# A change to a kernel

A Trainium2 kernel in raw Bass. Each change is traced through the code before it is run; then its result is given, and at the end why.

## The inputs

From the reference program:

~~~python
kernel_name = 'mk_adaln_d2_jaxref_r8_ff32f7'
~~~

The reference program's inputs, by name, type and shape:

~~~text
L0_attn_x: float32 [1, 1024, 512]
L0_attn_Wq: float32 [512, 512]
L0_attn_Wk: float32 [128, 512]
L0_attn_Wv: float32 [128, 512]
L0_attn_Wo: float32 [512, 512]
L0_ffn_gate_w: float32 [512, 8]
L0_ffn_up_w: float32 [512, 1024]
L0_ffn_down_w: float32 [1024, 512]
L0_ffn_fc1_w: float32 [512, 256]
L0_ffn_fc2_w: float32 [256, 512]
L0_ffn_expert_w: float32 [256, 256]
L0_ffn_ln_gamma: float32 [512]
L0_ffn_ln_beta: float32 [512]
L0_c: float32 [1, 512]
L0_wmod: float32 [512, 3072]
L1_attn_w_down: float32 [128, 512]
L1_attn_b_down: float32 [128]
L1_attn_w_up: float32 [512, 128]
L1_attn_b_up: float32 [512]
L1_attn_gate1: float32 []
L1_attn_hy_in_w: float32 [552, 128]
L1_attn_hy_conv_w: float32 [288, 1, 7]
L1_attn_hy_conv_b: float32 [288]
L1_attn_hy_dt_bias: float32 [4]
L1_attn_hy_A_log: float32 [4]
L1_attn_hy_D: float32 [4]
L1_attn_hy_fcD_w: float32 [4, 256]
L1_attn_hy_norm_w: float32 [256]
L1_attn_hy_out_w: float32 [128, 256]
L1_ffn_w1: float32 [1376, 512]
L1_ffn_w3: float32 [1376, 512]
L1_ffn_w2: float32 [512, 1376]
L1_ffn_lora_A1: float32 [16, 512]
L1_ffn_lora_B1: float32 [1376, 16]
L1_ffn_lora_A3: float32 [16, 512]
L1_ffn_lora_B3: float32 [1376, 16]
L1_ffn_lora_A2: float32 [16, 1376]
L1_ffn_lora_B2: float32 [512, 16]
L1_c: float32 [1, 512]
L1_wmod: float32 [512, 3072]
~~~

## The kernel

This version passes the check below. Parts that the changes do not touch are left out, as marked.

~~~python
from contextlib import ExitStack
import concourse.bass as bass
from concourse import mybir
F32 = mybir.dt.float32
F32R = mybir.dt.float32r
BF16 = mybir.dt.bfloat16
ALU = mybir.AluOpType
ACT = mybir.ActivationFunctionType
AXX = mybir.AxisListType.X
P = 128
T = 1024
D = 512
NT = T // P
KC = D // P
HALF = T // 2
NKV, G, DH = 8, 4, 16
# ... lines 17 to 29 left out
HT_W, ACT_W, WR_W = 0, 8192, 8192 + 22528
# ... lines 31 to 35 left out
HT_B = SB0
ACT_B = SB0 + 4 * ACT_W
WR_B = SB0 + 4 * WR_W
class Order:
    def __init__(self):
        self.n = 0
        self.at = {}
    def add(self, name):
        assert name not in self.at, name
        self.at[name] = (self.n, 0)
# ... lines 46 to 50 left out
    def before(self, name, turn=0):
        base, per = self.at[name]
        return base + turn * per if per else base
class Banks:
    def __init__(self):
        self.count = [0] * 8
        self.at = {}
        self.next = 0
    def add(self, name, bank=None):
        assert name not in self.at, name
# ... lines 61 to 63 left out
        self.at[name] = (bank, self.count[bank], 0)
        self.count[bank] += 1
    def loop(self, names, turns):
        start = list(self.count)
        mine = []
        for name in names:
            self.add(name)
            mine.append((name, *self.at[name][:2]))
# ... lines 72 to 76 left out
    def get(self, name, turn=0):
        b, c, per = self.at[name]
        return b, (c + turn * per if per else c)
# ... lines 80 to 84 left out
MIXER_POOL = list(MIXER)
# ... lines 86 to 88 left out
MIXER_POOL.remove(("out", 1, 1))
MIXER_POOL.insert(MIXER_POOL.index(("up", 1, 0)), ("out", 1, 1))
MIXER_POOL.remove(("ln", 0, 1))
# ... lines 92 to 94 left out
def plan():
# ... lines 96 to 100 left out
    for hf in range(2):
# ... lines 102 to 106 left out
    for hf in range(2):
        banks.add(("vT", hf))
    banks.attn = list(banks.count)
    banks.add("modT")
    for hf in range(2):
# ... lines 112 to 116 left out
    for t in range(NT):
# ... lines 118 to 120 left out
    for hf in range(2):
# ... lines 122 to 128 left out
    for hf in range(2):
        for m in range(2):
            banks.add(("eo", hf, m))
    for t in range(NT):
# ... lines 133 to 136 left out
    for kind, y, hf in MIXER:
# ... lines 138 to 163 left out
    for hf in range(2):
# ... lines 165 to 177 left out
    for hf in range(2):
# ... lines 179 to 196 left out
    pieces.add("hin")
    pieces.add("fcd")
    pieces.add("hout")
    pieces.add("wup")
    for c in range(3):
        pieces.add(("w13", c))
    pieces.loop([("w13", "L", 0), ("w13", "L", 1)], HC1 // 2 - 1)
    base = pieces.at[("w13", 0)][0]
    pieces.at[("w13", "even")] = (base + 2, 2)
    pieces.at[("w13", "last")] = (base + HC1 - 1, 0)
    for k in range(W2_PIECES):
        pieces.add(("w2", k))
    prods.loop([("up", j, hf) for j in range(2) for hf in range(2)], HC0 // 2)
    for hf in range(2):
        for j in range(2):
            prods.add(("g", "F", j, hf))
    prods.loop([("g", "L", j, hf) for j in range(2) for hf in range(2)], HC1 // 2 - 1)
    for hf in range(2):
        prods.add(("g", "E", 0, hf))
    return banks, pieces, prods
SUNITS = [(i, gp, kh) for i in range(NT) for gp in range(2) for kh in range(1 if i < 4 else 2)]
NS = len(SUNITS)
AHEAD = 6
CTX_AT = AHEAD + 2
def width(s):
    i, _, kh = SUNITS[s]
    return min(P * (i + 1), 512) if kh == 0 else P * (i - 3)
def slots_before(h, s=0):
    if isinstance(h, int) and h < 2:
        return h * (NS + 2) + s
    base = h * (NS + 4) - 4
    if s == "ctx":
        return base + CTX_AT
    return base + s + (2 if s >= CTX_AT else 0)
def ctx_at(n):
    if isinstance(n, int) and n >= NKV - 2:
        return slots_before(NKV) + 2 * (n - (NKV - 2))
    return slots_before(n + 2, "ctx")
def body_steps(nxt, nxt2, ctx):
    todo = []
    if nxt:
        for s in range(AHEAD, NS):
            if s == CTX_AT and ctx:
                todo.append(("ctx", -1, None, 1400))
            todo.append(("s", 1, s, 110 + 2 * width(s)))
        todo.append(("max", 1, None, 1600))
        todo.append(("mod", 1, None, 300))
    elif ctx:
        todo.append(("ctx", -1, None, 1400))
    if nxt2:
        todo += [("s", 2, s, 110 + 2 * width(s)) for s in range(AHEAD)]
# ... lines 248 to 272 stand in the diff
        cursor = [MISC_B]
        def at(name, shape, dt, offset=None):
            if offset is None:
                offset = cursor[0]
                size = 4 if dt in (F32, F32R) else 2
                for n in shape[1:]:
                    size *= n
                cursor[0] += (size + 31) // 32 * 32
            return nc.alloc_sbuf_tensor_at(name, shape, dt, offset=offset)
        def sem(name):
            return ctx.enter_context(nc.semaphore(name))
        AR = at("arena", [P, AR_WORDS], F32R, SB0)
        def ar(word, *dims):
            n = 1
            for d in dims:
                n *= d
            v = AR[:, word:word + n]
            if len(dims) == 2:
                v = v.rearrange("p (a b) -> p a b", b=dims[1])
            if len(dims) == 3:
                v = v.rearrange("p (a b c) -> p a b c", b=dims[1], c=dims[2])
            return v
        K = 256
        hT = [ar(HT_W, KC, T), ar(HT_W + KC * T, KC, T)]
        x = at("x", [P, NT, D], F32, X_B)
        xnb = at("xnb", [P, 4, D], F32, XN_B)
        raw = at("raw", [P, 2, 1024], F32, RAW_B)
        full = at("full", [P, 2, D], F32, FULL_B)
        Qst = at("Qst", [99, NKV, G, T], BF16, ACT_B)
        Kst = at("Kst", [99, NKV, T], BF16, ACT_B + 65536)
        vtok = at("vtok", [P, NT, P], F32, ACT_B + 81920)
        wq2 = at("wq2", [P, 1024], F32, ACT_B + 81920)
        vr = at("vr", [P, NT, 32], F32, ACT_B + 81920 + 4096)
        mt = at("mt", [32, 2, P], F32, ACT_B + 81920 + 5120)
        mparts = at("mparts", [32, 3, P], BF16, ACT_B + 81920 + 6144)
        maskb = at("maskb", [P, 2, P], BF16, ACT_B + 81920 + 7168)
        Wqkv = [ar(WR_W, KC, 768), ar(WR_W + 3072, KC, 768)]
        cosb = at("cosb", [P, T], F32, WR_B + 24 * 1024)
        sinb = at("sinb", [P, T], F32, WR_B + 28 * 1024)
        rsw = at("rsw", [P, 2, HALF], F32, WR_B + 32 * 1024)
        rq = [at(f"rq{k}", [P, HALF], F32, WR_B + b * 1024) for k, b in enumerate((36, 38, 46))]
        parts = [at(f"parts{k}", [P, 3, HALF], BF16, b)
# ... lines 315 to 326 stand in the diff
        u = [ar(ACT_W, HC0, T), ar(ACT_W + 32 * K, HC0, T)]
        lat = [ar(ACT_W + 64 * K, 2, T), ar(ACT_W + 72 * K, 2, T)]
        gg = at("gg", [P, D], F32, ACT_B + 80 * 1024)
        bb = at("bb", [P, D], F32, ACT_B + 82 * 1024)
        Wex = [ar(ACT_W + 84 * K, 2, LAT), ar(ACT_W + 86 * K, 2, LAT)]
        yb = at("yb", [P, 2, D], F32, ACT_B + 84 * 1024)
        gb0 = at("gb0", [P, D], F32, ACT_B + 40 * 1024)
        gb0t = at("gb0t", [P, D], F32, ACT_B + 42 * 1024)
        Wg = [ar(ACT_W + 60 * K, KC, NE), ar(ACT_W + 60 * K + 32, KC, NE)]
        lg = at("lg", [NE, T], F32, ACT_B + 56 * 1024)
# ... lines 337 to 343 stand in the diff
        xs = at("xs", [P, 2, T], F32, ACT_B + 12 * 1024)
        xsr = [ar(ACT_W + 20 * K, 2, T), ar(ACT_W + 28 * K, 2, T)]
        sz = at("sz", [P, 2, T], F32, ACT_B + 36 * 1024)
        yzr = [ar(ACT_W + 44 * K, 2, T), ar(ACT_W + 52 * K, 2, T)]
        sq = at("sq", [P, 2, T], F32, ACT_B + 60 * 1024)
        hob = [ar(ACT_W + 68 * K, T), ar(ACT_W + 72 * K, T)]
        hof = at("hof", [P, T], F32, ACT_B + 76 * 1024)
        yz = at("yz", [P, 2, T], F32, ACT_B + 80 * 1024)
        dg = at("dg", [P, 4, P], F32, WR_B + 8 * 1024)
        rb = at("rb", [P, HALF], F32, WR_B + 10 * 1024)
        Wdn = [ar(WR_W + 40 * K, KC, P), ar(WR_W + 42 * K, KC, P)]
        Whi = [ar(WR_W + 44 * K, 4, P), ar(WR_W + 46 * K, 4, P)]
        Wfd = [ar(WR_W, 2, 2, P), ar(WR_W + 2 * K, 2, 2, P)]
        Who = [ar(WR_W + 4 * K, 2, P), ar(WR_W + 5 * K, 2, P)]
        Wuo = [ar(WR_W + 12 * K, D), ar(WR_W + 14 * K, D)]
        rt = at("rt", [P, NT, D], F32, WR_B + 16 * 1024)
        Abc = at("Abc", [P, D], F32, WR_B + 32 * 1024)
        Bbc = at("Bbc", [P, D], F32, WR_B + 34 * 1024)
        t36 = at("t36", [P, D], F32, WR_B + 36 * 1024)
        t38 = at("t38", [P, D], F32, WR_B + 38 * 1024)
        gT = [ar(ACT_W, HC1, T), ar(ACT_W + 44 * K, HC1, T)]
        W13 = [[ar(WR_W + 16 * K * 0 + (8 * s) * K, 2, KC, P), ar(WR_W + (8 * s + 4) * K, 2, KC, P)] for s in range(2)]
        w2_at = [WR_W + (16 + 4 * k) * K for k in range(4)] + [WR_W + 4 * k * K for k in range(4)]
        w2_at += [HT_W + 4 * k * K for k in range(HC1 - 8)]
        W2 = [[ar(w, D), ar(w + 2 * K, D)] for w in w2_at]
        Ast = at("Ast", [LROWS, 2432], BF16, WR_B + 36 * 1024)
        Bst = at("Bst", [LROWS, 3328], BF16, WR_B + 36 * 1024 + 4864)
        gb1 = at("gb1", [P, D], F32, WR_B + 34 * 1024)
        gb1t = at("gb1t", [P, D], F32, WR_B + 32 * 1024)
        ident = at("ident", [P, P], F32)
        identb = at("identb", [P, P], BF16)
        sc32 = at("sc32", [P, KC, 2, 16], F32)
        cols = at("cols", [P, 18], F32)
        modc = at("modc", [P, 40], F32)
        mod0c = at("mod0c", [P, 8], F32)
        st = at("st", [P, 4, 6], F32)
        mv = at("mv", [P, 2, 4, 2], F32)
        ve = at("ve", [P, 4], F32)
        rs = at("rs", [P, 2, 4], F32)
        mh = at("mh", [P, 4], F32)
        hms = at("hms", [P, 4], F32)
        hrs = at("hrs", [P, 4], F32)
        yst = at("yst", [P, 2, 6], F32)
        ymv = at("ymv", [P, 2, 2], F32)
        yve = at("yve", [P, 2, 1], F32)
        yrs = at("yrs", [P, 2, 1], F32)
        sce = at("sce", [P, 9], F32)
        alf = at("alf", [P, 2], F32)
        mxp = at("mxp", [P, 2, G, NT], F32)
        nm = at("nm", [P, G * NT], F32)
        rec = at("rec", [P, 2, G, 4], F32)
        top = at("top", [P, NT, 8], F32)
        s2 = at("s2", [P, NT], F32)
        ones = at("ones", [P, P], F32)
        assert cursor[0] <= 229344, cursor[0]
        C_C, C_G, C_BD, C_CW, C_CB, C_D, C_NW = 0, 8, 9, 10, 12, 14, 16
        ps = ctx.enter_context(nc.psum_tensor("ps", [P, 8, 512], F32))
        qscr = nc.dram_tensor("q_parts", (3, DH, NKV, G, T), BF16, kind="Internal").ap()
        kscr = nc.dram_tensor("k_parts", (3, DH, NKV, T), BF16, kind="Internal").ap()
# ... lines 403 to 426 left out
        t_full, exp_done, pv_done = sem("scoresT_ready"), sem("exp_done"), sem("pv_done")
# ... lines 428 to 449 left out
        def filled(eng, job, turn=0):
            b, n = banks.get(job, turn)
            eng.wait_ge(full_b[b], n + 1)
            return b
        def evacuated(eng, job, turn=0):
            b, n = banks.get(job, turn)
            eng.wait_ge(read_b[b], n + 1)
        def bank_of(eng, job, turn=0):
            b, n = banks.get(job, turn)
            if not (isinstance(n, int) and n == 0):
# ... lines 460 to 474 left out
        class Chain:
# ... lines 476 to 491 left out
            def leave(self, turns):
                assert self.n - self.at == self.per, (self.n - self.at, self.per)
# ... lines 494 to 497 left out
        assert sum(n for _, n in Q_ROWS) == sum(K_ROWS) == 6
        block = ctx.enter_context(nc.Block())
        @block.sync
        def _(sp):
            def load_piece(name, src, cols_, turn=0):
                n = pieces.before(name, turn)
                s = piece_slot(name)
                if not (isinstance(n, int) and n < 2):
# ... lines 506 to 511 left out
            sp.dma_start(ident[:, :], a["ident"]).then_inc(ident_in, 16)
# ... lines 513 to 533 left out
            for k, (n0, n1) in enumerate(((0, 2), (2, NKV))):
# ... lines 535 to 540 left out
            b, n = banks.get(("qkv", 1, 5))
# ... lines 542 to 558 left out
            with sp.Fori(0, NKV - 3) as k:
                head_dmas(k + 2, True)
            head_dmas(NKV - 1, False)
            sp.wait_ge(modrow_out, 32 * NKV)
# ... lines 563 to 578 left out
            sp.wait_ge(s_read, ctx_at(NKV - 1) + 2)
# ... lines 580 to 589 left out
            filled(sp, ("routed", NT - 1))
# ... lines 591 to 614 left out
            sp.wait_ge(r_ready, NT)
# ... lines 616 to 622 left out
            for t in range(NT):
                evacuated(sp, ("down", t // 4, t % 4))
                sp.dma_start(out[t * P:(t + 1) * P, :], x[:, t, :]).then_inc(out_done, 16)
            sp.wait_ge(out_done, 16 * NT)
        @block.tensor
        def _(pe):
            def mm(outp, lhs, rhs, start, stop):
                return nc.tensor.matmul(outp, lhs, rhs, start=start, stop=stop, skip_group_check=True)
            def mm3(outp, lhs, rhs, start, stop):
                mm(outp, lhs[0], rhs[0], start, False)
                mm(outp, lhs[0], rhs[1], False, False)
                return mm(outp, lhs[1], rhs[0], False, stop)
            def hilo(pair, f):
                return f(pair[0]), f(pair[1])
            def ln_turn(L, hf):
                pe.wait_ge(ln_xn, 8 * L + 4 * hf + 4)
                for c in range(KC):
                    b = bank_of(pe, ("ln", L, hf, c))
                    for t in range(4):
                        last = nc.tensor.transpose(ps[:, b, t * P:(t + 1) * P], xnb[:, t, c * P:(c + 1) * P],
                                                   ident[:, :])
                    last.then_inc(full_b[b], 1)
            tok = [slice(0, HALF), slice(HALF, T)]
            def tl(t):
                return slice(t * P, (t + 1) * P)
# ... lines 648 to 650 left out
            for kc in range(KC):
                for q in range(4):
                    last = mm(ps[32 * q:32 * q + 32, b, 0:256], sc32[:, kc, :, :].rearrange("p l m -> p (l m)"), wm0[:, kc, 256 * q:256 * q + 256],
# ... lines 654 to 658 left out
            for k in range(2):
                last = nc.tensor.transpose(ps[:, b, k * P:(k + 1) * P], full[:, 0, k * P:(k + 1) * P], ident[:, :])
            last.then_inc(full_b[b], 1)
            ln_turn(0, 0)
            for hf in range(2):
                ln_split(pe, 0, hf)
                for m in range(6):
                    if hf == 0 and m == 0:
                        weights(pe, ("wqkv", 1))
                        pe.wait_ge(wq2_done, 1)
                    b = bank_of(pe, ("qkv", hf, m))
                    for kc in range(KC):
                        last = mm3(ps[:, b, :], hilo(Wqkv, lambda w: w[:, kc, m * P:(m + 1) * P]),
                                   hilo(hT, lambda h: h[:, kc, tok[hf]]), kc == 0, kc == KC - 1)
                    last.then_inc(full_b[b], 1)
                    if (hf, m) == (0, 0):
                        ln_turn(0, 1)
            for hf in range(2):
                evacuated(pe, ("qkv", hf, 5))
                b = bank_of(pe, ("vT", hf))
                for t in range(4):
                    last = nc.tensor.transpose(ps[:, b, tl(t)], full[:, hf, tl(t)], ident[:, :])
                last.then_inc(full_b[b], 1)
            def s_unit(h, s):
                slot = s % 2
                i, gp, kh = SUNITS[s]
                w = width(s)
                before = slots_before(h, s)
                if not isinstance(before, int) or before >= 2:
                    pe.wait_ge(s_read, before - 1)
                diag = kh == (0 if i < 4 else 1)
                for e in range(2):
                    o = ps[:, 2 * slot + e, :]
                    last = mm(o[:, 0:w], Qst[0:KROWS, bass.ds(h, 1), 2 * gp + e, i * P:(i + 1) * P]
                              .rearrange("p n t -> p (n t)"),
                              Kst[0:KROWS, bass.ds(h, 1), 512 * kh:512 * kh + w].rearrange("p n t -> p (n t)"),
                              True, not diag)
                    if diag:
                        last = mm(o[:, w - P:w], identb[:, :], maskb[:, 0, :], False, True)
                last.then_inc(s_full, 1)
            def max_turn(h):
                pe.wait_ge(s_read, slots_before(h, NS) - 1)
                pe.wait_ge(nm_ready, h + 1)
                nc.tensor.transpose(ps[0:32, 0, 0:P], nm[:, :], ident[:, :]).then_inc(s_full, 1)
            def mod_step(h):
                pe.wait_ge(s_read, slots_before(h, NS + 1) - 1)
                pe.wait_ge(wmr_in, 16 * h + 16)
                w = MODW // 4
                for kc in range(KC):
                    for q in range(4):
                        last = mm(ps[32 * q:32 * q + 32, 2, 0:w], sc32[:, kc, :, :].rearrange("p l m -> p (l m)"),
                                  wmr[:, kc, w * q:w * q + w], kc == 0, kc == KC - 1)
                last.then_inc(s_full, 1)
            def t_unit(n, k):
                j, i = TUNITS[k]
                if k == 0:
                    pe.wait_ge(mrow_in, 48 * n + 48)
                if k >= 2:
                    pe.wait_ge(exp_done, n * NTU + k - 1)
                o = ps[:, 4 + k % 2, :].rearrange("p (g t) -> p g t", g=G)
                last = mm(o, Kst[:, bass.ds(n, 1), j * P:(j + 1) * P].rearrange("p n t -> p (n t)"),
                          Qst[:, bass.ds(n, 1), :, i * P:(i + 1) * P].rearrange("p n g t -> p (n g) t"),
                          True, i > j)
# ... lines 722 to 736 stand in the diff
                    pe.wait_ge(o_copied, 2 * n + b + 1)
                    for g in range(G):
                        last = nc.tensor.transpose(ps[:, 2 * b, tl(g)], ot[:, b, tl(g)], ident[:, :])
# ... lines 740 to 749 stand in the diff
                        elif what == "max":
                            max_turn(n + d)
                        elif what == "mod":
# ... lines 753 to 760 stand in the diff
            pe.wait_ge(k_ones, 3)
            pe.wait_ge(stack_in[0], 16 * 6)
            for s in range(NS):
                s_unit(0, s)
            max_turn(0)
            mod_step(0)
            for s in range(AHEAD):
                s_unit(1, s)
            pe.wait_ge(stack_in[1], 16 * 6)
            head_body(0, True, True, False)
            with pe.Fori(0, NKV - 3) as k:
# ... lines 772 to 777 stand in the diff
            b = bank_of(pe, "modT")
            nc.tensor.transpose(ps[:, b, 0:40], full[0:40, 1, 0:P], ident[0:40, 0:40]).then_inc(full_b[b], 1)
            for hf in range(2):
# ... lines 781 to 787 stand in the diff
                if t % 4 == 0:
                    for c in range(KC):
                        evacuated(pe, ("aT", t // 4, c))
                b = bank_of(pe, ("wo", t))
                for kc in range(KC):
                    last = mm3(ps[:, b, :], hilo(aTr, lambda h: h[:, kc, tl(t)]), hilo(Wo, lambda w: w[:, kc, :]),
                               kc == 0, kc == KC - 1)
                last.then_inc(full_b[b], 1)
                if t == 5:
                    ln_turn(1, 0)
            for hf in range(2):
                ln_split(pe, 1, hf)
                weights(pe, "gate")
                b = bank_of(pe, ("gate", hf))
                for kc in range(KC):
                    last = mm3(ps[0:NE, b, :], hilo(Wg, lambda w: w[:, kc, :]), hilo(hT, lambda h: h[:, kc, tok[hf]]),
                               kc == 0, kc == KC - 1)
                last.then_inc(full_b[b], 1)
                for m in range(2):
                    b = bank_of(pe, ("fc1", hf, m))
                    for kc in range(KC):
                        last = mm3(ps[:, b, :], hilo(Wf1, lambda w: w[:, m, kc, :]),
                                   hilo(hT, lambda h: h[:, kc, tok[hf]]), kc == 0, kc == KC - 1)
                    last.then_inc(full_b[b], 1)
                if hf == 0:
                    ln_turn(1, 1)
            evacuated(pe, ("gate", 0))
            evacuated(pe, ("gate", 1))
            b = bank_of(pe, "gateT")
            for t in range(NT):
                last = nc.tensor.transpose(ps[:, b, NE * t:NE * t + NE], lg[:, tl(t)], ident[0:NE, 0:NE])
            last.then_inc(full_b[b], 1)
            with pe.Fori(0, HC0 // 2) as i:
                for j in range(2):
                    weights(pe, ("up", j), i)
                    for hf in range(2):
                        b = bank_of(pe, ("up", j, hf), i)
                        for kc in range(KC):
                            last = mm3(ps[:, b, :], hilo(Wup[j], lambda w: w[:, kc, :]),
                                       hilo(hT, lambda h: h[:, kc, tok[hf]]), kc == 0, kc == KC - 1)
                        last.then_inc(full_b[b], 1)
            weights(pe, "expert")
            for hf in range(2):
                for m in range(2):
                    evacuated(pe, ("fc1", hf, m))
                for m in range(2):
                    b = bank_of(pe, ("eo", hf, m))
                    for kc in range(2):
                        last = mm3(ps[:, b, :], hilo(Wex, lambda w: w[:, kc, m * P:(m + 1) * P]),
                                   hilo(lat, lambda h: h[:, kc, tok[hf]]), kc == 0, kc == 1)
                    last.then_inc(full_b[b], 1)
            pe.wait_ge(pr_lo, 2 * HC0)
            for t in range(NT):
# ... lines 841 to 843 left out
                for kc in range(HC0):
                    last = mm3(ps[:, b, :], hilo(u, lambda h: h[:, kc, tl(t)]), hilo(Wd0, lambda w: w[:, kc, :]),
# ... lines 846 to 853 left out
                for kc in range(2):
                    last = mm3(ps[:, b, :], hilo(eo, lambda h: h[:, kc, tl(t)]), hilo(Wf2, lambda w: w[:, kc, :]),
# ... lines 856 to 859 left out
            def lora(name, c, turn=0):
                for which, (kind, o) in enumerate((("lora", 0), ("lora3", HC1 * P))):
                    b = bank_of(pe, (kind, *name), turn)
                    for kc in range(KC):
                        last = mm(ps[:, b, kc * P:(kc + 1) * P],
# ... lines 865 to 867 left out
            for kind, y, hf in MIXER:
# ... lines 869 to 896 left out
                elif kind == "out":
                    pe.wait_ge(sq_ready, 4 * y + 2 * hf + 2)
                    b = bank_of(pe, ("ssq", y, hf))
                    for t in range(4):
                        for kc in range(2):
                            last = mm(ps[:, b, t:t + 1], sq[:, kc, tl(4 * hf + t)], ones[:, 0:1], kc == 0, kc == 1)
# ... lines 903 to 909 left out
                elif kind == "scale":
                    pe.wait_ge(dg_ready, 2 * y + hf + 1)
                    b = bank_of(pe, ("rbc", y, hf))
                    mm(ps[:, b, :], ones[:, :], dg[:, :, :].rearrange("p t n -> p (t n)"), True, True)\
# ... lines 914 to 918 left out
                elif kind == "up":
# ... lines 920 to 923 left out
                    for t in range(4 * hf, 4 * hf + 4):
                        b = bank_of(pe, ("wup", t))
                        mm3(ps[:, b, :], hilo(hob, lambda h: h[:, tl(t)]), Wuo, True, True).then_inc(full_b[b], 1)
# ... lines 927 to 935 left out
            def lora2(c):
                b = bank_of(pe, ("lora2", c))
                mm(ps[:, b, :], Ast[:, 1024 + c * P:1024 + (c + 1) * P], Bst[:, 2 * HC1 * P:2 * HC1 * P + D], True, True)\
# ... lines 939 to 955 left out
            def down(q, c, t):
                b = bank_of(pe, ("down", q, t)) if c == 0 else banks.get(("down", q, t))[0]
                last = mm3(ps[:, b, :], hilo(gT, lambda h: h[:, c, tl(4 * q + t)]), W2[c], c == 0, c == HC1 - 1)
# ... lines 959 to 975 left out
        def _(act):
# ... lines 977 to 985 left out
                A(turned_chunk(c), ps[:, b, :], ACT.Identity, scale=scale, bias=bias).then_inc(read_b[b], 1)
            def split_hi(job, dst):
                b = filled(act, job)
                A(dst, ps[:, b, :], ACT.Copy).then_inc(sp_hi, 1)
            tok = [slice(0, HALF), slice(HALF, T)]
            act.wait_ge(c_in, 16)
            A(sce[:, :], cols[:, 0:9], ACT.Exp, scale=-1.0).then_inc(c_exp, 1)
            b = filled(act, "mod0")
            A(full[:, 0, 0:256], ps[:, b, 0:256], ACT.Copy).then_inc(read_b[b], 1)
            def wqkv_hi(k):
                if k < 2:
                    src = raw[:, raw_loaded(act, ("wqkv", k)), :]
                else:
                    act.wait_ge(wq2_in, 16)
                    src = wq2[:, :]
                A(Wqkv[0].rearrange("p c n -> p (c n)")[:, 1024 * k:1024 * k + 1024], src, ACT.Copy).then_inc(wq_hi, 1)
            wqkv_hi(0)
            evacuated(act, "mod0T")
            for c in range(2):
                ln_full(0, 0, c, mod0c[:, 4 + c:5 + c], mod0c[:, c:c + 1])
            wqkv_hi(1)
            wqkv_hi(2)
            for c in range(2, KC):
                ln_full(0, 0, c, mod0c[:, 4 + c:5 + c], mod0c[:, c:c + 1])
            for c in range(KC):
                ln_full(0, 1, c, mod0c[:, 4 + c:5 + c], mod0c[:, c:c + 1])
            for n in range(11):
                if n:
                    act.wait_ge(part_r, n)
                    A(parts[(n - 1) % 3][:, 1, :], rq[(n - 1) % 3][:, :], ACT.Copy).then_inc(part_m, 1)
                if n < 10:
                    act.wait_ge(rope_q, n + 1)
                    if n >= 3:
                        act.wait_ge(part_out[n % 3], 48 * (n // 3))
                    A(parts[n % 3][:, 0, :], rq[n % 3][:, :], ACT.Copy).then_inc(part_h, 1)
                if n % 5 == 4:
                    hf = n // 5
                    b = filled(act, ("qkv", hf, 5))
                    if hf == 0:
                        ln_split(act, 0, 1)
                    A(full[:, hf, :], ps[:, b, :], ACT.Copy).then_inc(read_b[b], 1)
            for s in range(3):
                act.wait_ge(part_out[s], 48 * (4 if s == 0 else 3))
            for k, (n0, n1) in enumerate(((0, 2), (2, NKV))):
                r = 0
                for part, n in Q_ROWS:
                    src = qscr[part, :, n0:n1, :, :].rearrange("d n g t -> d (n g t)")
                    act.dma_start(Qst[DH * r:DH * (r + n), n0:n1, :, :].rearrange("p n g t -> p (n g t)"),
                                  src.unsqueeze(0).to_broadcast([n, DH, (n1 - n0) * G * T])).then_inc(stack_in[k], 16)
                    r += n
            for hf in range(2):
                b = filled(act, ("vT", hf))
# ... lines 1038 to 1044 stand in the diff
                    A(ot[:, b, :], ps[:, 6 + b, :], ACT.Copy).then_inc(o_copied, 1)
            def head_body(n, first):
                for k in range(NTU):
                    if k == 2 and not first:
# ... lines 1049 to 1055 stand in the diff
            with act.Fori(0, NKV - 2) as k:
                head_body(k + 2, False)
            copy_ctx(NKV - 1)
            for hf in range(2):
                for c in range(KC):
                    split_hi(("aT", hf, c), aTr[0][:, c, tok[hf]])
            evacuated(act, "modT")
            for hf in range(2):
                for c in range(KC):
                    ln_full(1, hf, c, modc[:, 8 + c:9 + c], modc[:, 4 + c:5 + c])
                b = filled(act, ("gate", hf))
                A(lg[:, tok[hf]], ps[0:NE, b, :], ACT.Copy).then_inc(read_b[b], 1)
                for m in range(2):
                    split_hi(("fc1", hf, m), lat[0][:, m, tok[hf]])
            def relu_unit(i, j, hf):
                name = ("up", j, hf)
                s = prods.at[name][0] % 2
                b = filled(act, name, i)
                A(full[:, s, :], ps[:, b, :], ACT.Relu).then_inc(pr_first, 1)
                evacuated(act, name, i)
                A(u[0][:, bass.ds(2 * i + j, 1), tok[hf]].rearrange("p o n -> p (o n)"), xnb[:, s, :], ACT.Copy)\
                    .then_inc(pr_hi, 1)
            def down_hi(i, j):
                s = raw_loaded(act, ("down", j), i)
                A(Wd0[0][:, bass.ds(2 * i + j, 1), :].rearrange("p o n -> p (o n)"), raw[:, s, 0:D], ACT.Copy)\
                    .then_inc(dn_hi, 1)
            def up_turn(i, more):
                for j in range(2):
                    if j == 0:
                        down_hi(i, 1)
                    elif more:
                        down_hi(i + 1, 0)
                    for hf in range(2):
                        relu_unit(i, j, hf)
            ln_split(act, 1, 1)
            down_hi(0, 0)
            with act.Fori(0, HC0 // 2 - 1) as i:
                up_turn(i, True)
            up_turn(HC0 // 2 - 1, False)
            for hf in range(2):
                for m in range(2):
                    split_hi(("eo", hf, m), eo[0][:, m, tok[hf]])
            act.wait_ge(s_top, 1)
            for t in range(NT):
                if t == NT - 1:
                    act.wait_ge(y_var, t)
                    for c in range(KC):
                        ln_full(2, 0, c, modc[:, 20 + c:21 + c], modc[:, 16 + c:17 + c])
                    act.wait_ge(ln_lo_v, 2 * (2 * 2 + 0) + 2)
                elif t >= 2:
                    act.wait_ge(y_var, t - 1)
                b = filled(act, ("routed", t))
# ... lines 1108 to 1119 left out
            for kind, y, hf in MIXER:
                if kind == "ln":
                    act.wait_ge(y_var, NT)
# ... lines 1123 to 1161 left out
            filled(act, ("wup", NT - 1))
# ... lines 1163 to 1188 left out
        def _(dve):
# ... lines 1190 to 1221 left out
            def split_lo(order_n, job, hi, dst):
                dve.wait_ge(sp_hi, order_n + 1)
                b = banks.get(job)[0]
# ... lines 1225 to 1249 left out
            def first_modulation():
                dve.wait_ge(ident_in, 16)
                V.tensor_copy(identb[:, :], ident[:, :]).then_inc(k_ones, 1)
# ... lines 1253 to 1257 left out
            for hf in range(2):
# ... lines 1259 to 1265 left out
                V.memset(vr[:, :, 16:32], 1.0).then_inc(v_ones, 1)
                V.memset(Kst[KROWS:KROWS + 3, 3:NKV, :], 1.0).then_inc(k_ones, 1)
# ... lines 1268 to 1298 left out
            def maxima(h):
# ... lines 1300 to 1303 left out
                if not (isinstance(h, int) and h == 0):
# ... lines 1305 to 1312 left out
                if not (isinstance(h, int) and h == 0):
                    dve.wait_ge(modrow_out, 32 * h)
                V.tensor_copy(full[:, 0, 0:MODW // 4], ps[:, 2, 0:MODW // 4]).then_inc(s_read, 1)
            def ctx_norm(n):
                for b in range(2):
# ... lines 1318 to 1320 left out
                    V.tensor_tensor(att[:, 4 * b:4 * b + 4, bass.ds(n * G * DH, G * DH)]
# ... lines 1322 to 1324 left out
            def head_body(n, nxt, nxt2, ctx):
                for _, what, d, s in body_steps(nxt, nxt2, ctx):
# ... lines 1327 to 1340 left out
            with dve.Fori(0, NKV - 3) as k:
                chain.enter(k, 5)
                head_body(k + 1, True, True, True)
            chain.leave(NKV - 3)
            head_body(NKV - 2, True, False, True)
            dve.wait_ge(ga_in, 16)
            floor_gate(gabc[:, :], gtmp[:, :]).then_inc(ga_ready, 1)
            head_body(NKV - 1, False, False, True)
            ctx_norm(NKV - 1)
# ... lines 1350 to 1363 left out
            for t in range(NT):
# ... lines 1365 to 1385 left out
            for t in range(NT):
# ... lines 1387 to 1425 left out
            for t in range(NT + 1):
                if t == NT - 1:
                    ln_hi_(2, 0)
                if t < NT:
# ... lines 1430 to 1441 left out
                if t == NT:
# ... lines 1443 to 1449 left out
            dve.wait_ge(x_mlp, NT)
# ... lines 1451 to 1470 left out
            for kind, y, hf in MIXER:
# ... lines 1472 to 1474 left out
                elif kind == "in" and (y, hf) == (0, 1):
                    for t in range(4, NT):
# ... lines 1477 to 1509 left out
                elif kind == "dg":
# ... lines 1511 to 1513 left out
                    V.tensor_tensor(dg[:, :, :], ident[:, :].unsqueeze(1).to_broadcast([P, 4, P]),
# ... lines 1515 to 1595 left out
        def _(pool):
# ... lines 1597 to 1606 left out
                r = raw[:, s, at:at + n]
                link(tscopy(hi, r))
                ins = nc.gpsimd.tensor_tensor(lo, r, hi.bitcast(F32), ALU.subtract)
                if last:
                    ins.then_inc(piece_done, 1)
            count = nc.gpsimd.alloc_register("count_waited_for")
            def wait_before(sem_, value):
                if isinstance(value, int):
                    pool.wait_ge(sem_, value)
                else:
                    nc.gpsimd.reg_add(count, value, 0)
                    pool.wait_ge(consts, 1)
                    pool.wait_ge(sem_, count)
            def rstd(L, hf):
                pool.wait_ge(ln_var, 2 * L + hf + 1)
                nc.gpsimd.tensor_tensor(rs[:, hf, :], ve[:, :], mh[:, :], ALU.pow).then_inc(ln_rstd, 1)
            def ln_lo_(L, hf):
                for c in range(0, KC, 2):
                    n = 8 * L + 4 * hf + c
                    pool.wait_ge(ln_hi, n + 1)
                    nc.gpsimd.tensor_tensor(hT[1][:, c, tok[hf]], turned_chunk(c), hT[0][:, c, tok[hf]].bitcast(F32),
                                            ALU.subtract).then_inc(ln_lo_g, 1)
            wq = [w.rearrange("p c n -> p (c n)") for w in Wqkv]
            def wqkv_lo(k):
                pool.wait_ge(wq_hi, k + 1)
                cols_ = slice(1024 * k, 1024 * k + 1024)
                nc.gpsimd.tensor_tensor(wq[1][:, cols_], raw[:, piece_slot(("wqkv", k)), :], wq[0][:, cols_].bitcast(F32),
                                        ALU.subtract).then_inc(piece_done, 1)
            rstd(0, 0)
            wqkv_lo(0)
            wqkv_lo(1)
            ln_lo_(0, 0)
            rstd(0, 1)
            ln_lo_(0, 1)
            pool.wait_ge(trig_in, 32)
            for n in range(11):
                if n < 10:
                    pool.wait_ge(rope_sw, n + 1)
                    nc.gpsimd.tensor_tensor(rsw[:, n % 2, :], rsw[:, n % 2, :], sinb[:, tok[n // 5]], ALU.mult)\
                        .then_inc(rope_sin, 1)
                if n:
                    pool.wait_ge(part_m, n)
                    nc.gpsimd.tensor_tensor(parts[(n - 1) % 3][:, 2, :], rq[(n - 1) % 3][:, :], parts[(n - 1) % 3][:, 1, :],
                                            ALU.subtract).then_inc(part_l, 1)
            pool.wait_ge(lraw_in, 16)
            link(tscopy(lpart[:, 0, :], lraw[:, :]))
            link(nc.gpsimd.tensor_tensor(lraw[:, :], lraw[:, :], lpart[:, 0, :], ALU.subtract))
            link(tscopy(lpart[:, 1, :], lraw[:, :]))
            nc.gpsimd.tensor_tensor(lpart[:, 2, :], lraw[:, :], lpart[:, 1, :], ALU.subtract).then_inc(lpart_ready, 1)
            evacuated(pool, ("vT", 0))
            evacuated(pool, ("vT", 1))
# ... lines 1658 to 1664 stand in the diff
            head_v(NKV - 1)
            for j in range(KC):
                k, half = divmod(j, 2)
                if j == 0:
                    pool.wait_ge(ga_ready, 1)
                    pool.wait_ge(part_l, 10)
                if half == 0:
                    raw_loaded(pool, ("wo", k))
                r = raw[:, piece_slot(("wo", k)), D * half:D * half + D]
                link(nc.gpsimd.tensor_tensor(r, r, gabc[:, :], ALU.mult))
                split(("wo", k), D, Wo[0][:, j, :], Wo[1][:, j, :], loaded=True, last=half == 1, at=D * half)
            split("fc1", 1024, Wf1[0].rearrange("p a b c -> p (a b c)"), Wf1[1].rearrange("p a b c -> p (a b c)"))
            pool.wait_ge(s_read, ctx_at(NKV - 1) + 2)
            split("gate", KC * NE, Wg[0].rearrange("p a b -> p (a b)"), Wg[1].rearrange("p a b -> p (a b)"))
            split("expert", 2 * LAT, Wex[0].rearrange("p a b -> p (a b)"), Wex[1].rearrange("p a b -> p (a b)"))
            rstd(1, 0)
            ln_lo_(1, 0)
            rstd(1, 1)
            ln_lo_(1, 1)
            def up_pieces(turn, j):
                c = 2 * turn + j
                s = piece_slot(("up", j))
                if isinstance(turn, int) and turn == 0:
                    filled(pool, ("fc1", 1, 1))
                else:
                    filled(pool, ("up", j, 1), turn - 1)
                split(("up", j), D, Wup[j][0].rearrange("p a b -> p (a b)"), Wup[j][1].rearrange("p a b -> p (a b)"),
                      turn)
                pool.wait_ge(dn_hi, c + 1)
                nc.gpsimd.tensor_tensor(Wd0[1][:, bass.ds(c, 1), :].rearrange("p o n -> p (o n)"),
                                        raw[:, piece_slot(("down", j)), 0:D],
                                        Wd0[0][:, bass.ds(c, 1), :].rearrange("p o n -> p (o n)").bitcast(F32),
                                        ALU.subtract).then_inc(piece_done, 1)
            for j in range(2):
                up_pieces(0, j)
            with pool.Fori(0, HC0 // 2 - 1) as i:
                chain.enter(i, 2)
                for j in range(2):
                    up_pieces(i + 1, j)
            chain.leave(HC0 // 2 - 1)
            for j in range(2):
                filled(pool, ("up", j, 1), HC0 // 2 - 1)
            split("fc2", 1024, Wf2[0].rearrange("p a b -> p (a b)"), Wf2[1].rearrange("p a b -> p (a b)"))
            split("wdown", D, Wdn[0].rearrange("p a b -> p (a b)"), Wdn[1].rearrange("p a b -> p (a b)"))
            split("hin", D, Whi[0].rearrange("p a b -> p (a b)"), Whi[1].rearrange("p a b -> p (a b)"))
            pool.wait_ge(gg_ready, 1)
            pool.wait_ge(ln_xn, 16)
            for t in range(NT):
                nc.gpsimd.tensor_tensor(x[:, t, :], x[:, t, :], bb[:, :], ALU.add).then_inc(bb_added, 1)
                pool.wait_ge(y_var, t + 1)
                nc.gpsimd.tensor_tensor(yrs[:, t % 2, :], yve[:, t % 2, :], mh[:, 0:1], ALU.pow).then_inc(y_rstd, 1)
# ... lines 1716 to 1774 left out
def _rope(np):
# ... lines 1776 to 1785 left out
    return (np.tile(np.concatenate([cos, cos]), (NKV, 1)).astype(f),
            np.tile(np.concatenate([-sin, sin]), (NKV, 1)).astype(f))
def _layout(np, i):
# ... lines 1789 to 1794 left out
    wq = g("L0_attn_Wq").T.reshape(D, NKV, G, DH).transpose(0, 2, 1, 3).reshape(D, D)
# ... lines 1796 to 1798 left out
    d["ident"] = np.eye(P, dtype=np.float32)
# ... lines 1800 to 1854 left out
~~~

## The check

Each version is built for the chip and then run in the instruction-level simulator with its race detector on. The run must end, and the outputs must be finite and agree with the reference within bounds. A version can fail by a data race, a semaphore race, a deadlock, NaN or inf, wrong values, a read of memory that it has not written, or a refusal by the build. The simulator fills memory that was never written with NaN and refuses most reads of bytes that still belong to an earlier tile.

## Change 1, to the kernel above

~~~diff
--- before.py
+++ after.py
@@ -248,25 +248,29 @@
     total = sum(x[3] for x in todo)
     out, sofar = [], 0
     for what, d, s, cost in todo:
-        step = sofar * (NTU + 1) // max(total, 24000)
+        step = sofar * NTU // max(total, 24000)
         out.append((max(step, 3) if what == "ctx" else step, what, d, s))
         sofar += cost
     return out
+ROUNDS = NT + 1
 def transposed_units():
-    units, used = [], {}
-    for j in range(NT):
-        left = list(range(j, NT))
-        while left:
-            i = min(left, key=lambda i: (used.get(i % 4, -1), -i))
-            left.remove(i)
-            used[i % 4] = len(units)
-            units.append((j, i))
+    units = []
+    for r in range(ROUNDS):
+        for p in range(4):
+            units.append((r, p) if r <= p else (r - p - 1, NT - 1 - p))
     return units
+def strip(i):
+    return min(i, NT - 1 - i)
+def att_slot(i):
+    return i if i < 4 else NT + 3 - i
 TUNITS = transposed_units()
 NTU = len(TUNITS)
-LAG = 3
-PRING = 6
-assert NTU % PRING == 0 and NTU % 2 == 0
+PRING = 12
+assert NTU % PRING == 0 and NTU == 4 * ROUNDS
+for r in range(ROUNDS):
+    assert sorted(strip(i) for _, i in TUNITS[4 * r:4 * r + 4]) == list(range(4))
+for i in range(NT):
+    assert [j for j, k in TUNITS if k == i] == list(range(i + 1))
 def adaln_two_blocks(nc, a, out):
     banks, pieces, prods = plan()
     with ExitStack() as ctx:
@@ -315,12 +319,12 @@
                  for k, b in enumerate((WR_B + 40 * 1024, WR_B + 43 * 1024, XN_B))]
         wm0 = at("wm0", [P, KC, 1024], F32, ACT_B)
         wmr = at("wmr", [P, KC, MODW], F32, WR_B)
-        att = at("att", [P, NT, D], F32, HT_B)
-        pr = at("pr", [P, PRING, D], F32, HT_B + 16384)
-        ot = at("ot", [P, 2, D], F32, HT_B + 16384 + PRING * 2048)
+        att = at("att", [P, NT, D], F32, WR_B + 16 * 1024)
+        pr = at("pr", [P, PRING, D], F32, HT_B)
+        ot = at("ot", [P, 2, D], F32, HT_B + PRING * 2048)
         gabc = at("gabc", [P, D], F32, WR_B + 12 * 1024)
         gtmp = at("gtmp", [P, D], F32, WR_B + 14 * 1024)
-        Wo = [ar(WR_W + 24 * K, KC, D), ar(WR_W + 32 * K, KC, D)]
+        Wo = [ar(WR_W + 32 * K, KC, D), ar(WR_W + 40 * K, KC, D)]
         lraw = at("lraw", [P, 720], F32, XN_B)
         lpart = at("lpart", [P, 3, 720], BF16, XN_B + 2912)
         aTr = [ar(ACT_W, KC, T), ar(ACT_W + 16 * K, KC, T)]
@@ -337,7 +341,7 @@
         eo = [ar(HT_W, 2, T), ar(HT_W + 2048, 2, T)]
         Wd0 = [ar(WR_W, HC0, D), ar(WR_W + 16 * K, HC0, D)]
         Wf2 = [ar(WR_W + 32 * K, 2, D), ar(WR_W + 36 * K, 2, D)]
-        Wf1 = [ar(WR_W + 40 * K, 2, KC, P), ar(WR_W + 44 * K, 2, KC, P)]
+        Wf1 = [ar(WR_W, 2, KC, P), ar(WR_W + 4 * K, 2, KC, P)]
         Wup = [[ar(WR_W + (40 + 4 * s) * K, KC, P), ar(WR_W + (42 + 4 * s) * K, KC, P)] for s in range(2)]
         midf = at("midf", [P, T], F32, ACT_B)
         mid = [ar(ACT_W + 4 * K, T), ar(ACT_W + 8 * K, T)]
@@ -722,15 +726,17 @@
                 if i == j:
                     last = mm(o, identb[:, :], maskb[:, 1, :].unsqueeze(1).to_broadcast([P, G, P]), False, True)
                 last.then_inc(t_full, 1)
-            def pv(n, k):
-                j, i = TUNITS[k]
-                if k == 0:
+            def pv_round(n, r):
+                if r == 0:
                     pe.wait_ge(vr_ready, n + 1)
                     if not (isinstance(n, int) and n == 0):
                         pe.wait_ge(o_copied, 2 * n)
-                pe.wait_ge(exp_done, n * NTU + k + 1)
-                q = 32 * (i % 4)
-                mm(ps[q:q + 32, 6 + i // 4, :], vr[:, j, :], pr[:, k % PRING, :], j == 0, j == i).then_inc(pv_done, 1)
+                pe.wait_ge(exp_done, n * NTU + 4 * r + 4)
+                for k in range(4 * r, 4 * r + 4):
+                    j, i = TUNITS[k]
+                    q = 32 * strip(i)
+                    last = mm(ps[q:q + 32, 6 + i // 4, :], vr[:, j, :], pr[:, k % PRING, :], j == 0, j == i)
+                last.then_inc(pv_done, 1)
             def ctx_turn(n, at):
                 for b in range(2):
                     pe.wait_ge(s_read, at + b - 1)
@@ -740,10 +746,14 @@
                     last.then_inc(s_full, 1)
             def head_body(n, nxt, nxt2, ctx):
                 todo = body_steps(nxt, nxt2, ctx)
-                for k in range(NTU + LAG):
-                    if k < NTU:
-                        t_unit(n, k)
-                    while todo and (todo[0][0] <= k or k == NTU + LAG - 1):
+                for k in range(NTU):
+                    t_unit(n, k)
+                    if k % 4 == 1:
+                        if k > 4:
+                            pv_round(n, k // 4 - 1)
+                        elif not (isinstance(n, int) and n == 0):
+                            pv_round(n - 1, ROUNDS - 1)
+                    while todo and (todo[0][0] <= k or k == NTU - 1):
                         _, what, d, s = todo.pop(0)
                         if what == "s":
                             s_unit(n + d, s)
@@ -753,8 +763,6 @@
                             mod_step(n + d)
                         else:
                             ctx_turn(n - 1, ctx_at(n - 1))
-                    if k >= LAG:
-                        pv(n, k - LAG)
             for b in range(8):
                 if banks.attn[b]:
                     pe.wait_ge(read_b[b], banks.attn[b])
@@ -772,6 +780,7 @@
                 head_body(k + 1, True, True, True)
             head_body(NKV - 2, True, False, True)
             head_body(NKV - 1, False, False, True)
+            pv_round(NKV - 1, ROUNDS - 1)
             ctx_turn(NKV - 1, ctx_at(NKV - 1))
             pe.wait_ge(s_read, ctx_at(NKV - 1) + 2)
             pe.wait_ge(modc_in, 32)
@@ -781,7 +790,7 @@
                 for c in range(KC):
                     b = bank_of(pe, ("aT", hf, c))
                     for t in range(4):
-                        last = nc.tensor.transpose(ps[:, b, tl(t)], att[:, 4 * hf + t, c * P:(c + 1) * P], ident[:, :])
+                        last = nc.tensor.transpose(ps[:, b, tl(t)], att[:, att_slot(4 * hf + t), c * P:(c + 1) * P], ident[:, :])
                     last.then_inc(full_b[b], 1)
             weights(pe, ("wo", 1))
             for t in range(NT):
@@ -1038,7 +1047,7 @@
                 A(vtok[:, 4 * hf:4 * hf + 4, :].rearrange("p t n -> p (t n)"), ps[:, b, :], ACT.Copy)\
                     .then_inc(read_b[b], 1)
             def copy_ctx(n):
-                act.wait_ge(pv_done, n * NTU + NTU)
+                act.wait_ge(pv_done, n * ROUNDS + ROUNDS)
                 if not (isinstance(n, int) and n == 0):
                     act.wait_ge(s_full, ctx_at(n - 1) + 2)
                 for b in range(2):
@@ -1049,7 +1058,7 @@
                         copy_ctx(n - 1)
                     act.wait_ge(t_full, n * NTU + k + 1)
                     if k >= PRING or not first:
-                        act.wait_ge(pv_done, n * NTU + k - PRING + 1)
+                        act.wait_ge(pv_done, n * ROUNDS + (k - PRING) // 4 + 1)
                     A(pr[:, k % PRING, :], ps[:, 4 + k % 2, :], ACT.Exp, scale=float(DH) ** -0.5).then_inc(exp_done, 1)
             head_body(0, True)
             head_body(1, False)
@@ -1658,7 +1667,7 @@
             pool.wait_ge(v_ones, 1)
             def head_v(n):
                 if not (isinstance(n, int) and n == 0):
-                    wait_before(pv_done, n * NTU)
+                    wait_before(pv_done, n * ROUNDS)
                 nc.gpsimd.tensor_copy(vr[:, :, 0:DH], vtok[:, :, bass.ds(n * DH, DH)]).then_inc(vr_ready, 1)
             with pool.Fori(0, NKV - 1) as n:
                 head_v(n)
~~~

### Trace

1. Hunks in order.
- `body_steps`: scale `NTU + 1` becomes `NTU`.
- `transposed_units`: new order, `ROUNDS` = 9, `strip`, `att_slot`; `PRING` 6 to 12; `LAG` gone.
- `att` moves to WR+16K, `pr` (24 KiB) to HT_B, `ot` behind it; `Wo` to WR+32K and +40K.
- `Wf1` moves to WR+0 and +4K.
- `pv` becomes `pv_round`: four matmuls and one `pv_done`.
- PE `head_body`: rounds run at k%4==1, and the last round moves into the next head; its tail `pv` calls are removed.
- A final `pv_round(NKV - 1, ROUNDS - 1)` is added; the aT transposes use `att_slot`.
- ACT `copy_ctx`, the exp ring wait and pool `head_v` count rounds.

2. Unit order. For p=0, r=0 gives (0,0) and r=1..8 gives (0,7)..(7,7). For p=3, r=0..3 gives (0,3)..(3,3) and r=4..8 gives (0,4)..(4,4). There are 36 units, each i runs j=0..i in order, and 36 % 12 = 0. The new asserts hold.

3. Do start flags clear a neighbour's sum? The target is `ps[q:q + 32, 6 + i // 4, :]` with `q = 32 * strip(i)`. i=0..3 take bank 6 quadrants 0..3; i=7..4 take bank 7 quadrants 0..3. No two i share a bank and quadrant. The Trainium skill's PSUM page bounds the clearing to the written quadrants of that bank, so all groups stay separate. After the context transpose, strip s of bank 7 lands in `att` slot 4+s, and i=7-s. `att_slot(i)` = 11-i = 4+s agrees.

4. Is the ring wait right? Exp k=12 of head 0 waits `pv_done` >= (0)//4+1 = 1, so round 0 has released slots 0..3. At k=35 the wait is 23//4+1 = 6, so round 5 (units 20..23) has released slots 8..11. In head 1, k=0 waits 9-3+1 = 7, round 6 of head 0, units 24..27 in slots 0..3. At k=8 it waits 9, round 8, units 32..35. All are exact. One increment on the last of four matmuls covers the four, since matmuls complete in program order by the tensor engine page.

5. Can the rounds deadlock? Round r is issued after `t_unit(4r+5)`: k=5 gives round 0, k=33 gives round 7. Round 0 needs exp 3, whose scores were issued earlier. Exp 12 needs round 0, issued after unit 5. Round 8 of head n-1 is issued in head n after units 0 and 1; it waits 36n, and those exps need at most round 5. `copy_ctx(n-1)` at ACT k=2 waits 9n, met by that round. PE unit 2 waits `exp_done` 36n+1, and unit 3 waits 36n+2; both exps precede `copy_ctx` on ACT. The context step is held at 3 or later, and its `o_copied` arrives without further PE units. Round 0 of head n at k=5 waits `o_copied` 2n, also met. No cycle appears here.

6. The removed tail of PE `head_body` carried waits. The old `pv(n, 35)` ran `pe.wait_ge(exp_done, n * NTU + k + 1)` = 36n+36 before the head ended. Which later instruction relied on it? `t_unit` of the next head writes `ps[:, 4 + k % 2, :]`. For k=0 it waits only `mrow_in`; the bank-reuse wait is under `if k >= 2:`. So units 0 and 1 have no `exp_done` wait of their own.

7. Run the new boundary from head 0 to head 1.
- Unit 34 of head 0 writes bank 4; unit 35 writes bank 5.
- `t_unit(0, 35)` waits `exp_done` >= 34, that is exps 0..33.
- Round 7 at k=33 waited 32.
- Head 1: `t_unit(1, 0)` waits `mrow_in` >= 96 and writes bank 4. ACT's exp 34, the 35th increment, reads bank 4.
- `t_unit(1, 1)` writes bank 5, and exp 35 reads bank 5, the 36th increment.
- Only then does `pv_round(0, 8)` wait for 36, after both writes.
The greatest `exp_done` wait PE has passed before unit 0 is 34, one short; before unit 1 it is two short.

8. Could another wait close it indirectly? The todo steps at the end of head 0 wait `s_read`, incremented by DVE on score slots, maxima and mod copies; the printed ones tie to `s_full`, not to exps. `mrow_in` for head 1 derives from score maxima whose inputs PE issued before unit 35, hence behind at most exp 33 through PE. The `head_dmas` and DVE score bodies are left out, so nothing is assumed about them. On ACT, `copy_ctx(0)` follows exps 34 and 35, but its `o_copied` is waited on only in head 1 from k=3. `head_v(1)` waits `pv_done` 9, which comes from the late round. The printed code has no edge from exp 34 to unit 0.

9. The same holds at each later head boundary, the loop's turns included: unit 35 waits 36n+34 and unit 0 of n+1 nothing more. The write is a `start=True` matmul over all 128 partitions of the bank ACT may be reading. The PSUM page calls a TensorE write beside a ScalarE read in one bank and quadrant a collision, and otherwise the scores would be overwritten before exp reads them.

10. Memory moves. `Wf1` at WR+0..8K meets `wmr`: pool reaches it after `ga_ready`, which DVE gives after head 6's body with the last mod copy, so PE has read `wmr`. `Wd0` hi in the same bytes starts on ACT after `split_hi(("fc1", 1, 1))`, hence after PE's fc1 reads. `Wo` at WR+32..48K meets `rsw`, `rq` and `parts`; `part_l` 10 and `ga_ready`, late behind the stack loads, cover these. `Wup` over `Wo` lo waits for fc1 filled, after the wo matmuls.

11. `att` at WR+16..32K meets `Wqkv` and the rope tables, finished before the first context write. `pr` plus `ot` ends at HT+28K, as large as `att` plus `pr` before; the later hT writes of VectorE and GpSimd follow the last `copy_ctx` and the modT evacuation, after PE's context transposes. Pool's `head_v` wait of 9n matches the final round of head n-1, and the last head has its added round before `ctx_turn`.

12. Forecast: numbering, placement and ring are consistent, and no hang is expected. The fault met first is the unordered reuse of PSUM banks 4 and 5 at the head boundary, between PE's units 0 and 1 and ACT's exps 34 and 35. It is missing on every schedule in the printed waits, so the race detector should report it ahead of any wrong value.

Verdict before the run: it fails with a data race (chance of passing: 7 in 100).

### Result

The version failed with a data race.

~~~text
PsumBankConflict: PSUM bank conflict (core 0): Activation READ(ps) and the earlier PE WRITE(ps) both use PSUM bank 4, partitions 0-31, and nothing orders them: the earlier instruction is PE instruction #498 and engine Activation is only synchronized with PE instructions through #494.
Prior Instruction I-1105 :  PE Matmult out=[dt.float32@ps_set+2048:[[4096, 128], [1, 512]]] in=[dt.bfloat16@maskb_61_set+128:[[256, 128], [0, 4], [1, 128]], dt.bfloat16@identb_104_set:[[128, 128], [1, 128]]] start_tensor_calc=False stop_tensor_calc=True tile_size=(128, 128) tile_position=(0, 0)  update:S[scoresT_ready]++1
Current Instruction I-4100 : ACT Activation wait:S[pv_done]>=6 out=[dt.float32@pr_74_set+5120:[[6144, 128], [1, 512]]] in=[dt.float32@ps_set+2048:[[4096, 128], [1, 512]], 0, 0.25, 0] func=ActivationFunctionType.Exp  update:S[exp_done]++1
~~~

## Trying a fix

Steps 6 and 7 found this. Activation I-4100, writing `pr` slot 10 behind `pv_done` >= 6, is head 0's exp 34. PE #498 (I-1105) is the mask matmul of head 1's unit 0, in bank 4. Both early units need the `exp_done` wait at later heads.

~~~diff
--- before.py
+++ after.py
@@ -718,5 +718,5 @@
                 if k == 0:
                     pe.wait_ge(mrow_in, 48 * n + 48)
-                if k >= 2:
+                if k >= 2 or not (isinstance(n, int) and n == 0):
                     pe.wait_ge(exp_done, n * NTU + k - 1)
                 o = ps[:, 4 + k % 2, :].rearrange("p (g t) -> p g t", g=G)
~~~

Unit 0 of head n now waits for 36n-1 exps and unit 1 for 36n, exactly the last readers of banks 4 and 5. Exps 34 and 35 need only scores already issued and round 5, so the wait cannot close a cycle. Head 0 keeps its `read_b` guard. The remaining risk is a second fault from the moved buffers, whose users are partly left out; the printed orderings look sufficient. Chance of passing: 88 in 100.

The patched version passed the check.

The run confirms the one-line patch in the simulator; the patched version was not run on a chip. It cures the fault: unit 0 of a later head waits for exactly the exp that last read bank 4, unit 1 for the one that read bank 5. It gives up the unsafe overlap of those writes with the reads, and leaves the rounds and the larger ring whole. The forecast rested partly on left-out users of the moved buffers.

## Why change 1 failed

The rule is that a TensorE write into a reused PSUM bank must be ordered after the last read of the quadrants of that bank that it writes. Before the change, the tail `pv` call of unit 35 waited for all 36 exps of its head. This held PE back at the boundary, although `t_unit` exempted `k` of 0 and 1. A chip would be harmed too: the Trainium skill's PSUM page says that a TensorE write beside a ScalarE read in one bank and quadrant collides, and a write that lands earlier replaces the scores.

The trace in hindsight. The forecast was right, and steps 6, 7 and 9 decided it. The message names only the bank 4 half of the pair. The bank 5 half, unit 1 against exp 35, is closed by the same repaired line. Step 8's remark on `mrow_in` and step 10's cover for `rsw`, `rq` and `parts` lean on left-out lines. The passing run of the patched version, with one line changed, supports steps 3 to 5, 10 and 11 on the quadrants, the ring, the moved buffers and the absence of a deadlock, though no run tested those hunks alone.

To carry over. When a software pipeline's tail is moved into the next loop turn, list the semaphore waits the tail carried. Check that the next turn's first writes to each reused PSUM bank, which a test such as `k >= 2` may exempt, are still ordered after the last reader of the quadrants they write, by a wait of their own or through another wait.
